# A change to a kernel

A Trainium2 kernel in raw Bass. Each change is traced through the code before it is run; then its result is given, and at the end why.

## The inputs

From the reference program:

~~~python
kernel_name = 'mk_flamingo_gated_d1_seqx_r4_c4e83a'
~~~

The reference program's inputs, by name, type and shape:

~~~text
x: float32 [8, 512, 256]
ctx_1024: float32 [8, 512, 256]
g_xattn: float32 [1]
g_ffn: float32 [1]
L0_xattn_Wq: float32 [256, 256]
L0_xattn_Wk: float32 [256, 256]
L0_xattn_Wv: float32 [256, 256]
L0_xattn_Wo: float32 [256, 256]
L0_ffn_Wg: float32 [256, 8]
L0_ffn_bg: float32 [8]
L0_ffn_W1: float32 [8, 256, 256]
L0_ffn_b1: float32 [8, 256]
L0_ffn_W2: float32 [8, 256, 256]
L0_ffn_b2: float32 [8, 256]
~~~

## The kernel

This version passes the check below. Parts that the changes do not touch are left out, as marked.

~~~python
from contextlib import ExitStack
import concourse.bass as bass
from concourse import mybir
ALU = mybir.AluOpType
ACT = mybir.ActivationFunctionType
AX = mybir.AxisListType
F32 = mybir.dt.float32
BF16 = mybir.dt.bfloat16
I32 = mybir.dt.int32
U32 = mybir.dt.uint32
P = 128
D = 256
KC = D // P
H = 16
EPS = 1e-5
GB = 4
T8 = 8
T_DVE = 4
# ... lines 19 to 26 stand in the diff
    if isinstance(value, int) and value <= 0:
        return
    eng.wait_ge(sem, value)
def wait_apart(eng, sem, value, passed):
    if isinstance(value, int) and value <= 0:
# ... lines 32 to 34 left out
class Steps:
    def __init__(self, eng, sem, call, per_call):
        self.eng, self.sem, self.base, self.per, self.at = eng, sem, call * per_call, per_call, 0
    def then(self, ins, passed=None):
        ins.then_inc(self.sem, 1)
        self.at += 1
        assert self.at <= self.per
        if passed is None:
            self.eng.wait_ge(self.sem, self.base + self.at)
        else:
            wait_apart(self.eng, self.sem, self.base + self.at, passed)
def flamingo_block(nc, x, ctx_t, g_x, g_f, w_qkvo, wg, bg, w1b, w2, b2, consts, out):
    tokens = x.shape[0]
    tiles = tokens // P
    pairs = tiles // 2
    region = tokens + P
    blocks = tiles + E
    x_v = x.rearrange("(p j) d -> p j d", p=P)
    rows = nc.dram_tensor("routed_rows", (E * region + P, ROW), F32).ap()
    with ExitStack() as stack:
        def sb(name, shape, dt=F32):
            return stack.enter_context(nc.sbuf_tensor("sb_" + name, shape, dt))
        def ps(name, shape):
            return stack.enter_context(nc.psum_tensor("ps_" + name, shape, F32))
        def sem(name):
            return stack.enter_context(nc.semaphore(name))
        cst = sb("cst", [P, C_BLK + blocks])
        wt = sb("wt", [P, 4, KC, D])
        wg_sb = sb("wg", [P, KC, E])
        bg_sb = sb("bg", [P, E])
        w2_sb = sb("w2", [P, E, KC, D])
        b2_sb = sb("b2", [P, E, D])
        gates = sb("gates", [P, 2])
        tg = sb("tg", [P, 2])
        tri = sb("tri", [P, P], BF16)
        ones = sb("ones", [P, P], BF16)
        neg_half = sb("neg_half", [P, 2])
        x_sb = sb("x", [P, tiles, D])
        ct = sb("ct", [P, KC, 2, P])
# ... lines 74 to 77 left out
        xn = sb("xn", [P, 2, D])
        xt = sb("xt", [P, KC, 2, P])
        y_q = sb("y_q", [P, 32, H])
        y_k = sb("y_k", [P, 32, H])
# ... lines 82 to 87 stand in the diff
        pe_x = sb("pe_x", [P, 2, 512])
        sm = sb("sm", [P, 2, 32])
        rs = sb("rs", [P, 2, 32])
        rt = sb("rt", [P, 2, 32])
        at = sb("at", [P, 2, GB, 4, H])
        om = sb("om", [P, 2, H, 32])
        cn = sb("cn", [P, 2, H, H])
        ot = sb("ot", [P, KC, 2, P])
        xs = sb("xs", [P, 2, ROW])
        st1 = sb("st1", [P, 2, 6])
        ve1 = sb("ve1", [P, 2])
        x1n = sb("x1n", [P, 2, D])
        x1t = sb("x1t", [P, KC, 2, P])
        lg = sb("lg", [P, 2, E])
# ... lines 102 to 106 left out
        base = sb("base", [P, E])
        rb = sb("rb", [P, 2, E])
        tot = sb("tot", [P, 2, E])
# ... lines 110 to 116 stand in the diff
        cmm = sb("cmm", [P, E, E])
        cum = sb("cum", [P, 2, E])
        org = sb("org", [P, E])
# ... lines 120 to 126 stand in the diff
        ht = [sb(f"ht_{i}", [P, KC, P]) for i in range(2)]
        yo = [sb(f"yo_{i}", [P, D]) for i in range(2)]
        yf = [sb(f"yf_{i}", [P, D]) for i in range(2)]
        tok_i = [sb(f"tok_i_{i}", [P, 1], U32) for i in range(2)]
        tr = [ps(f"tr{i}", [P, 512]) for i in range(2)]
        pr = [ps(f"pr{i}", [P, 512]) for i in range(2)]
# ... lines 133 to 135 left out
        x_in, ct_in = sem("x_in"), sem("ct_in")
        setup_step, consts_ok, zero_ok = sem("setup_step"), sem("consts_ok"), sem("zero_ok")
        tanh_ok = sem("tanh_ok")
        passed_dve, passed_pool = sem("passed_dve"), sem("passed_pool")
        ln_step, ln_var, ln_pow, ln_done = sem("ln_step"), sem("ln_var"), sem("ln_pow"), sem("ln_done")
        xt_done, xt_out = sem("xt_done"), sem("xt_out")
# ... lines 142 to 148 stand in the diff
        at_done, at_out = sem("at_done"), sem("at_out")
        sum_step, rt_done = sem("sum_step"), sem("rt_done")
        av_done = sem("av_done")
        om_done = sem("om_done")
        cn_done, ot_done, ot_out, wo_done = sem("cn_done"), sem("ot_done"), sem("ot_out"), sem("wo_done")
        res_step, res_var, res_pow, res_done = sem("res_step"), sem("res_var"), sem("res_pow"), sem("res_done")
        x1t_done, x1t_out, lg_done = sem("x1t_done"), sem("x1t_out"), sem("lg_done")
        pick_step, oh_done, rank_done = sem("pick_step"), sem("oh_done"), sem("rank_done")
        pos_step, rank_read, pos_done = sem("pos_step"), sem("rank_read"), sem("pos_done")
        routed = sem("routed")
# ... lines 159 to 165 stand in the diff
        stored = [sem(f"stored{i}") for i in range(2)]
        ident = cst[:, C_ID:C_ID + P]
        block = stack.enter_context(nc.Block())
        def slots(eng, pre, slot):
            pre()
            slot(0)
            slot(1)
            with eng.Fori(2, pairs - 1) as k:
                slot(k)
            slot(pairs - 1)
            slot(pairs)
            slot(pairs + 1)
        def has(k, shift):
            return not isinstance(k, int) or 0 <= k + shift < pairs
        def block_slots(eng, slot, skew):
            for b in range(4):
                slot(b, b, 0)
            with eng.Fori(1, blocks // 4 - 1) as turn:
                for q in range(4):
                    slot(4 * turn + q, q, turn)
            for b in range(blocks - 4, blocks + skew):
                slot(b, b % 4, b // 4)
        @block.sync
        def _(sp):
            def pre():
                sp.dma_start(cst[:], consts).then_inc(cst_in, 16)
                sp.dma_start(x_sb[:, 0:2, :], x_v[:, 0:2, :]).then_inc(x_in, 16)
                sp.dma_start(ct[:].rearrange("p a b c -> p (a b c)"), ctx_t[0]).then_inc(ct_in, 16)
                sp.dma_start(wt[:], w_qkvo).then_inc(wt_in, 16)
                sp.dma_start(gates[:, 0:1], g_x.partition_broadcast(P)).then_inc(gate_in, 16)
                sp.dma_start(gates[:, 1:2], g_f.partition_broadcast(P)).then_inc(gate_in, 16)
                sp.dma_start(wg_sb[:], wg).then_inc(gate_in, 16)
                sp.dma_start(bg_sb[:], bg.partition_broadcast(P)).then_inc(gate_in, 16)
            def load(n):
                sp.wait_ge(x_in, 16 * n)
                sp.dma_start(x_sb[:, bass.ds(2 * n, 2), :], x_v[:, bass.ds(2 * n, 2), :]).then_inc(x_in, 16)
                sp.wait_ge(v_done, n)
                sp.dma_start(ct[:].rearrange("p a b c -> p (a b c)"),
# ... lines 204 to 225 stand in the diff
        @block.tensor
# ... lines 227 to 233 stand in the diff
                        last = pe.transpose(tr[0][:, q:q + P], xn[:, s, kc * P:(kc + 1) * P], ident)
                last.then_inc(xt_done, 1)
            def project(src, w, bank, done):
                for s in range(2):
                    for kc in range(KC):
# ... lines 239 to 274 stand in the diff
                wait(pe, sub_done, 2 * n)
                if isinstance(n, int) and n == 0:
                    pe.wait_ge(zero_ok, 1)
                for s in range(2):
                    for g in range(GB):
                        for c in range(4):
                            i = (g * 4 + c) * 2 + s
                            q = s * 512 + g * P
                            last = pe.matmul(s_ps[32 * c:32 * c + H, q:q + P], lhsT=qt[:, i, :],
                                             rhs=kb[:, i, :, :].rearrange("p t j -> p (t j)"),
# ... lines 285 to 300 stand in the diff
                pe.wait_ge(vb_done, n + 1)
                wait(pe, om_done, 2 * n)
                for s in range(2):
                    pe.wait_ge(at_out, 2 * n + s + 1)
                    for g in range(GB):
                        for c in range(4):
                            i = (g * 4 + c) * 2 + s
                            q = s * 512 + g * P
                            last = pe.matmul(o_ps[32 * c:32 * c + H, q:q + P], lhsT=at[:, s, g, c, :],
                                             rhs=vb[:, i, :, :].rearrange("p t h -> p (t h)"),
                                             start=True, stop=True)
                    last.then_inc(av_done, 1)
            def transpose_o(n):
                pe.wait_ge(cn_done, n + 1)
                wait(pe, x1t_out, n)
                for kc in range(KC):
                    for s in range(2):
                        q = (kc * 2 + s) * P
                        last = pe.transpose(tr[1][:, q:q + P],
                                            cn[:, s, 8 * kc:8 * kc + 8, :].rearrange("p h i -> p (h i)"), ident)
                last.then_inc(ot_done, 1)
# ... lines 322 to 335 stand in the diff
                        last = pe.transpose(tr[1][:, q:q + P], x1n[:, s, kc * P:(kc + 1) * P], ident)
                last.then_inc(x1t_done, 1)
# ... lines 338 to 355 stand in the diff
                    scores(k)
                if has(k, -2):
# ... lines 358 to 393 stand in the diff
            def transpose_b(b, i):
                pe.wait_ge(xbn_done, b + 1)
                wait(pe, xbt_out, b - 1)
# ... lines 397 to 410 stand in the diff
                ex = pe.value_load(tab[0:1, 1, bass.ds(b, 1)], min_val=0, max_val=E - 1)
                pe.wait_ge(gelu_done, b + 1)
                wait(pe, yb_done, b - 1)
                for ic in range(KC):
                    last = pe.matmul(o_ps[:, 512 * i:512 * i + D], lhsT=ht[i][:, ic, :],
                                     rhs=w2_sb[:, bass.ds(ex, 1), ic, :].rearrange("p a d -> p (a d)"),
                                     start=(ic == 0), stop=(ic == KC - 1))
                last.then_inc(y_done, 1)
            pe.wait_ge(late_in, 32)
            pe.wait_ge(tab_done, 1)
            transpose_b(0, 0)
            def expert_slot(b, q, turn):
# ... lines 423 to 429 stand in the diff
                    layer2(b - 1, 1 - i)
            block_slots(pe, expert_slot, 1)
        @block.scalar
        def _(act):
            def copy_xt(n):
                act.wait_ge(xt_done, n + 1)
                wait(act, q_done, n)
                act.copy(xt[:].rearrange("p a b c -> p (a b c)"), tr[0][:]).then_inc(xt_out, 1)
            def copy_qt(n):
                act.wait_ge(qt_done, n + 1)
                wait(act, score_done, 2 * n)
                act.copy(qt[:].rearrange("p a b -> p (a b)"), tr[0][:]).then_inc(qt_out, 1)
# ... lines 442 to 460 stand in the diff
            def copy_at(n, s):
# ... lines 462 to 468 stand in the diff
                act.copy(ot[:].rearrange("p a b c -> p (a b c)"), tr[1][:]).then_inc(ot_out, 1)
            def copy_x1t(n):
                act.wait_ge(x1t_done, n + 1)
                wait(act, lg_done, n)
                act.copy(x1t[:].rearrange("p a b c -> p (a b c)"), tr[1][:]).then_inc(x1t_out, 1)
# ... lines 474 to 506 stand in the diff
                known = isinstance(b, int)
                if not known or b < blocks:
                    act.wait_ge(h_done, b + 1)
# ... lines 510 to 516 stand in the diff
            def copy_xbt(b, i):
                act.wait_ge(xbt_done, b + 1)
                wait(act, h_done, b - 1)
                act.copy(xbt[i][:].rearrange("p a b -> p (a b)"), tr[i][:, 0:KC * P]).then_inc(xbt_out, 1)
# ... lines 521 to 523 left out
        def _(dve):
            def norm_x(n):
                step = Steps(dve, ln_step, n, 3)
                dve.wait_ge(x_in, 16 * (n + 1))
                for s in range(2):
                    last = dve.bn_stats(st[:, s, :], x_sb[:, bass.ds(2 * n + s, 1), :].rearrange("p a d -> p (a d)"))
                step.then(last, passed_dve)
                for s in range(2):
                    last = dve.bn_aggr(mv[:, s, :], st[:, s, :])
                step.then(last)
                dve.tensor_scalar(ve[:], mv[:, :, 1], EPS, None, ALU.add).then_inc(ln_var, 1)
                dve.wait_ge(ln_pow, n + 1)
                wait(dve, xt_done, n)
                for s in range(2):
                    last = dve.tensor_scalar(xn[:, s, :], x_sb[:, bass.ds(2 * n + s, 1), :].rearrange("p a d -> p (a d)"),
                                             mv[:, s, 0:1], rstd[:, s:s + 1], ALU.subtract, ALU.mult)
                last.then_inc(ln_done, 1)
                step.then(dve.memset(st[:, 0, 0:1], 0.0))
            def turn_qk(n, done, done_t, y, bank, out_sem):
                dve.wait_ge(done, n + 1)
                wait(dve, done_t, n)
                dve.transpose(y[:].rearrange("p t h -> p h t"),
                              pr[bank][:].rearrange("p (s h i) -> p h s i", s=2, h=H)).then_inc(out_sem, 1)
            def turn_v(n):
                dve.wait_ge(v_done, n + 1)
                wait(dve, vt_done, n)
                dve.transpose(y_v[:].rearrange("p t j -> p j t"),
                              pr[0][:].rearrange("p (s h j) -> p j s h", s=2, h=H)).then_inc(yv_out, 1)
            def spread_k(n):
                dve.wait_ge(kt_out, n + 1)
                wait(dve, score_done, 2 * n)
                for t in range(T_DVE):
                    last = dve.tensor_scalar(kb[:, :, t, :], kt[:], cst[:, C_MASK + t:C_MASK + t + 1], None, ALU.mult)
                last.then_inc(kb_done, 1)
            def shift(n, s):
                dve.wait_ge(score_done, 2 * n + s + 1)
                sv = s_ps[:, 512 * s:512 * (s + 1)].rearrange("p (t j) -> p t j", j=H)
# ... lines 561 to 563 left out
                dve.tensor_tensor(pe_x[:, s, :].rearrange("p (t j) -> p t j", j=H), sv,
                                  mx[:, s, :].unsqueeze(2).broadcast_to([P, 32, H]), ALU.subtract).then_inc(sub_done, 1)
            def sums(n):
                step = Steps(dve, sum_step, n, 2)
                dve.wait_ge(exp_done, 2 * n + 2)
                step.then(dve.tensor_reduce(sm[:], pe_x[:].rearrange("p s (t j) -> p s t j", j=H), AX.X, ALU.add))
                step.then(dve.reciprocal(rs[:], sm[:]))
                wait(dve, cn_done, n)
                dve.transpose(rt[:].rearrange("p s t -> p (s t)"), rs[:].rearrange("p s t -> p (s t)")).then_inc(rt_done, 1)
            def turn_o(n):
                wait(dve, cn_done, n)
                for s in range(2):
                    dve.wait_ge(av_done, 2 * n + s + 1)
                    dve.transpose(om[:, s], o_ps[:, 512 * s:512 * (s + 1)].rearrange("p (t h) -> p h t", h=H)).then_inc(om_done, 1)
            def residual(n):
# ... lines 579 to 585 stand in the diff
                step.then(last, passed_dve)
                for s in range(2):
                    last = dve.bn_aggr(xs[:, s, D:D + 2], st1[:, s, :])
                step.then(last)
                dve.tensor_scalar(ve1[:], xs[:, :, D + 1], EPS, None, ALU.add).then_inc(res_var, 1)
                dve.tensor_copy(xs[:, :, D + 2], cst[:, bass.ds(C_TOK + 2 * n, 2)])
                dve.wait_ge(res_pow, n + 1)
                wait(dve, x1t_done, n)
                for s in range(2):
                    last = dve.tensor_scalar(x1n[:, s, :], xs[:, s, 0:D], xs[:, s, D:D + 1], xs[:, s, D + 1:D + 2],
                                             ALU.subtract, ALU.mult)
                last.then_inc(res_done, 1)
            def wide(ap):
                return ap.unsqueeze(1).broadcast_to([P, 2, E])
            def deep(ap):
                return ap.unsqueeze(2).broadcast_to([P, 2, E])
# ... lines 602 to 608 stand in the diff
                step.then(dve.tensor_reduce(lw[:], le[:], AX.X, ALU.max))
                wait(dve, rank_done, n)
                dve.tensor_tensor(oh[:], le[:], deep(lw[:]), ALU.is_equal)
                dve.tensor_tensor(oh_b[:], le[:], deep(lw[:]), ALU.is_equal).then_inc(oh_done, 1)
# ... lines 613 to 620 stand in the diff
                step.then(dve.tensor_reduce(pos[:], rb[:], AX.X, ALU.add))
                dve.tensor_copy(pos_i[:], pos[:]).then_inc(pos_done, 1)
                step.then(dve.tensor_tensor(base[:], base[:], tot[:, 0, :], ALU.add))
# ... lines 624 to 648 stand in the diff
                step = Steps(dve, setup_step, 0, 2)
                dve.memset(neg_half[:], -0.5)
                dve.memset(xs[:], 0.0)
                dve.memset(ones[:], 1.0)
                dve.memset(pad_row[:], 0.0)
                dve.memset(s_ps[:], 0.0)
                step.then(dve.memset(o_ps[:], 0.0))
                dve.memset(pad_row[:, D + 2:D + 3], 2.0 * tokens)
                dve.wait_ge(cst_in, 16)
                dve.tensor_copy(tri[:], cst[:, C_TRI:C_TRI + P])
                step.then(dve.tensor_copy(base[:], cst[:, C_BASE:C_BASE + E]))
# ... lines 660 to 684 stand in the diff
            step.then(dve.tensor_tensor(cmm[:], nb[:].unsqueeze(1).broadcast_to([P, E, E]),
                                        cst[:, C_TRI8:C_TRI8 + 64].rearrange("p (a b) -> p a b", a=E), ALU.mult))
            step.then(dve.tensor_reduce(cum[:, 0, :], cmm[:], AX.X, ALU.add))
            step.then(dve.tensor_tensor(cum[:, 1, :], cum[:, 0, :], nb[:], ALU.subtract))
            step.then(dve.scalar_tensor_tensor(org[:], cum[:, 1, :], -float(P), cst[:, C_BASE:C_BASE + E], ALU.mult, ALU.add))
            bnum = cst[:, C_BLK:C_BLK + blocks]
# ... lines 691 to 693 left out
            step.then(dve.tensor_tensor(bm[:, 0], be(cum[:, 0, :]), wb, ALU.is_le))
            step.then(dve.tensor_tensor(bm[:, 1], be(cum[:, 1, :]), wb, ALU.is_le))
            step.then(dve.tensor_tensor(bm[:, 1], bm[:, 1], bm[:, 0], ALU.subtract))
            step.then(dve.tensor_tensor(bm[:, 2], bm[:, 1], be(org[:]), ALU.mult))
            step.then(dve.tensor_reduce(br[:, 0:3], bm[:], AX.X, ALU.add))
            dve.tensor_scalar(tab[:, 1, :], br[:, 0, :], float(E - 1), None, ALU.min)
            step.then(dve.tensor_scalar(br[:, 3, :], bnum, float(P), -float(E * region), ALU.mult, ALU.add))
            step.then(dve.tensor_tensor(br[:, 3, :], br[:, 3, :], br[:, 1, :], ALU.mult))
            step.then(dve.tensor_tensor(br[:, 3, :], br[:, 3, :], br[:, 2, :], ALU.add))
            step.then(dve.tensor_scalar(tab[:, 0, :], br[:, 3, :], float(E * region), None, ALU.add))
            dve.sem_inc(tab_done, 1)
            def norm_b(b, q, turn):
                i = q % 2
                dve.wait_ge(xb_in[q], 16 * (turn + 1))
# ... lines 708 to 710 left out
            def finish(b, q, nth):
                i = q % 2
                ex = dve.value_load(tab[0:1, 1, bass.ds(b, 1)], min_val=0, max_val=E - 1)
                dve.wait_ge(y_done, b + 1)
                wait(dve, stored[i], 16 * nth)
                dve.tensor_tensor(yo[i][:], o_ps[:, 512 * i:512 * i + D],
                                  b2_sb[:, bass.ds(ex, 1), :].rearrange("p a d -> p (a d)"), ALU.add).then_inc(yb_done, 1)
                dve.tensor_copy(tok_i[i][:], xb[q][:, D + 2:D + 3])
                dve.wait_ge(yb_done, b + 1)
                dve.scalar_tensor_tensor(yf[i][:], yo[i][:], tg[:, 1:2], xb[q][:, 0:D], ALU.mult, ALU.add).then_inc(yf_done, 1)
# ... lines 721 to 730 left out
        def _(pool):
            def pow_x(n):
                pool.wait_ge(ln_var, n + 1)
                pool.tensor_tensor(rstd[:], ve[:], neg_half[:], ALU.pow).then_inc(ln_pow, 1)
            def pow_x1(n):
                pool.wait_ge(res_var, n + 1)
                pool.tensor_tensor(xs[:, :, D + 1], ve1[:], neg_half[:], ALU.pow).then_inc(res_pow, 1)
            def divide(n):
# ... lines 739 to 741 left out
                for s in range(2):
                    last = pool.tensor_tensor(cn[:, s], om[:, s, :, 0:H],
                                              rt[:, s, 0:H].unsqueeze(1).broadcast_to([P, H, H]), ALU.mult)
                last.then_inc(cn_done, 1)
            def route(n):
                pool.wait_ge(pos_done, n + 1)
                wait_apart(pool, res_done, n + 1, passed_pool)
                for s in range(2):
                    pool.indirect_dma_start(rows, bass.IndirectOffsetOnAxis(ap=pos_i[:, s:s + 1], axis=0),
                                            xs[:, s, :], None).then_inc(routed, 16)
            def slot(k):
                if has(k, -1):
                    divide(k - 1)
                if has(k, -2):
                    route(k - 2)
                if has(k, -1):
                    pow_x1(k - 1)
                if has(k, 2):
                    pow_x(k + 2)
            pool.wait_ge(consts_ok, 1)
            pow_x(0)
            pow_x(1)
            slot(0)
            slot(1)
            with pool.Fori(2, pairs - 2) as k:
# ... lines 767 to 777 stand in the diff
                pool.indirect_dma_start(out, bass.IndirectOffsetOnAxis(ap=tok_i[i][:, 0:1], axis=0),
                                        yf[i][:], None, bounds_check=tokens - 1, oob_is_err=False).then_inc(stored[i], 16)
            block_slots(pool, store, 0)
def kernel(x, ctx_1024, g_xattn, g_ffn, L0_xattn_Wq, L0_xattn_Wk, L0_xattn_Wv, L0_xattn_Wo, L0_ffn_Wg,
# ... lines 782 to 791 left out
    pairs = tiles // 2
    region = tokens + P
    blocks = tiles + E
    def chunked(w):
        return np.moveaxis(w.reshape(w.shape[:-2] + (KC, P, w.shape[-1])), -3, -2)
    ctx_t = a["ctx_1024"].reshape(P, pairs, 2, KC, P).transpose(1, 4, 3, 2, 0).reshape(pairs, P, KC * 2 * P)
    w_qkvo = np.stack([chunked(a[f"L0_xattn_W{n}"].T) for n in "qkvo"], axis=1)
    w1 = chunked(a["L0_ffn_W1"]).reshape(E, P, KC * D)
    b1 = a["L0_ffn_b1"].reshape(E, KC, P).transpose(0, 2, 1)
    w1b = np.concatenate([w1, b1], axis=2)
    w2 = chunked(a["L0_ffn_W2"]).transpose(1, 0, 2, 3)
    p = np.arange(P)
    consts = np.zeros((P, C_BLK + blocks), np.float32)
    consts[:, C_ID:C_ID + P] = np.eye(P)
    consts[:, C_TRI:C_TRI + P] = p[:, None] < p[None, :]
    consts[:, C_MASK:C_MASK + T8] = (p[:, None] // H) == np.arange(T8)[None, :]
# ... lines 808 to 814 stand in the diff
    ins = {
        "x_in": a["x"].reshape(tokens, D), "ctx_in": ctx_t, "gx_in": a["g_xattn"], "gf_in": a["g_ffn"],
        "wqkvo_in": w_qkvo, "wg_in": chunked(a["L0_ffn_Wg"]), "bg_in": a["L0_ffn_bg"], "w1_in_": w1b,
        "w2_in": w2, "b2_in": a["L0_ffn_b2"].reshape(-1), "consts_in": consts,
# ... lines 819 to 822 left out
    out = nc.dram_tensor("out_rows", (tokens, D), F32, kind="ExternalOutput").ap()
# ... lines 824 to 826 left out
~~~

## The check

Each version is built for the chip and then run in the instruction-level simulator with its race detector on. The run must end, and the outputs must be finite and agree with the reference within bounds. A version can fail by a data race, a semaphore race, a deadlock, NaN or inf, wrong values, a read of memory that it has not written, or a refusal by the build. The simulator fills memory that was never written with NaN and refuses most reads of bytes that still belong to an earlier tile.

## Change 1, to the kernel above

~~~diff
--- before.py
+++ after.py
@@ -19,8 +19,7 @@
 E = 8
 ROW = D + 4
 C_ID, C_TRI, C_MASK, C_REV, C_BASE, C_TRI8 = 0, P, 2 * P, 2 * P + 8, 2 * P + 16, 2 * P + 24
-C_LANE = C_TRI8 + 64
-C_TOK = C_LANE + 1
+C_TOK = C_TRI8 + 64
 C_NUM = C_TOK + 32
 C_BLK = C_NUM + 32
 def wait(eng, sem, value):
@@ -82,6 +81,7 @@
         y_v = sb("y_v", [P, 32, H])
         qt = sb("qt", [P, 32, H])
         kt = sb("kt", [P, 32, H])
+        vt = sb("vt", [P, 32, H])
         kb = sb("kb", [P, 32, T8, H])
         vb = sb("vb", [P, 32, T8, H])
         mx = sb("mx", [P, 2, 32])
@@ -110,7 +110,7 @@
         pos = sb("pos", [P, 2])
         pos_i = sb("pos_i", [P, 2], U32)
         pad_row = sb("pad_row", [P, ROW])
-        pad_i = sb("pad_i", [P, E], U32)
+        pad_i = sb("pad_i", [P, E], I32)
         cnt = sb("cnt", [P, E])
         nbm = sb("nbm", [P, E, 32])
         nb = sb("nb", [P, E])
@@ -120,7 +120,7 @@
         bm = sb("bm", [P, 3, blocks, E])
         br = sb("br", [P, 4, blocks])
         tab = sb("tab", [P, 2, blocks], I32)
-        w1_sb = [sb(f"w1_{i}", [P, KC * D + KC]) for i in range(2)]
+        w1_sb = [sb(f"w1_{i}", [P, KC * D + KC]) for i in range(4)]
         xb = [sb(f"xb_{i}", [P, ROW]) for i in range(4)]
         xbn = [sb(f"xbn_{i}", [P, D]) for i in range(2)]
         xbt = [sb(f"xbt_{i}", [P, KC, P]) for i in range(2)]
@@ -142,7 +142,7 @@
         q_done, k_done, v_done = sem("q_done"), sem("k_done"), sem("v_done")
         yq_out, yk_out, yv_out = sem("yq_out"), sem("yk_out"), sem("yv_out")
         qt_done, kt_done, vt_done = sem("qt_done"), sem("kt_done"), sem("vt_done")
-        qt_out, kt_out = sem("qt_out"), sem("kt_out")
+        qt_out, kt_out, vt_out = sem("qt_out"), sem("kt_out"), sem("vt_out")
         kb_done, vb_done = sem("kb_done"), sem("vb_done")
         score_done = sem("score_done")
         max_done, sub_done, exp_done = sem("max_done"), sem("sub_done"), sem("exp_done")
@@ -159,7 +159,7 @@
         pad_done, pad_in = sem("pad_done"), sem("pad_in")
         tab_step, tab_done = sem("tab_step"), sem("tab_done")
         xb_in = [sem(f"xb_in{i}") for i in range(4)]
-        w1_in = [sem(f"w1_in{i}") for i in range(2)]
+        w1_in = [sem(f"w1_in{i}") for i in range(4)]
         xbn_done, xbt_done, xbt_out = sem("xbn_done"), sem("xbt_done"), sem("xbt_out")
         h_done, gelu_done = sem("h_done"), sem("gelu_done")
         y_done, yb_done, yf_done = sem("y_done"), sem("yb_done"), sem("yf_done")
@@ -204,22 +204,26 @@
                              ctx_t[bass.ds(n, 1)].rearrange("a p f -> p (a f)")).then_inc(ct_in, 16)
             pre()
             load(1)
+            sp.wait_ge(consts_ok, 1)
+            sp.dma_start(rows[E * region:E * region + P, :], pad_row[:]).then_inc(pad_in, 16)
             sp.dma_start(w2_sb[:], w2).then_inc(late_in, 16)
             sp.dma_start(b2_sb[:].rearrange("p e d -> p (e d)"), b2.partition_broadcast(P)).then_inc(late_in, 16)
             with sp.Fori(2, pairs) as n:
                 load(n)
+            sp.wait_ge(pad_done, 1)
+            for e in range(E):
+                row = sp.value_load(pad_i[0:1, e:e + 1], min_val=0, max_val=E * region)
+                sp.dma_start(rows[bass.ds(row, P), :], pad_row[:]).then_inc(pad_in, 16)
             sp.wait_ge(tab_done, 1)
             sp.wait_ge(routed, 32 * pairs)
             sp.wait_ge(pad_in, 16 * (E + 1))
             def fetch(b, q, turn):
-                i = q % 2
                 row = sp.value_load(tab[0:1, 0, bass.ds(b, 1)], min_val=0, max_val=E * region)
                 ex = sp.value_load(tab[0:1, 1, bass.ds(b, 1)], min_val=0, max_val=E - 1)
                 wait(sp, yf_done, b - 3)
                 sp.dma_start(xb[q][:], rows[bass.ds(row, P), :]).then_inc(xb_in[q], 16)
-                wait(sp, h_done, b - 1)
-                wait(sp, gelu_done, b - 1)
-                sp.dma_start(w1_sb[i][:], w1b[bass.ds(ex, 1)].rearrange("a p f -> p (a f)")).then_inc(w1_in[i], 16)
+                wait(sp, gelu_done, b - 3)
+                sp.dma_start(w1_sb[q][:], w1b[bass.ds(ex, 1)].rearrange("a p f -> p (a f)")).then_inc(w1_in[q], 16)
             block_slots(sp, fetch, 0)
             for i in range(2):
                 sp.wait_ge(stored[i], 8 * blocks)
@@ -227,7 +231,7 @@
         def _(pe):
             def transpose_x(n):
                 pe.wait_ge(ln_done, n + 1)
-                wait(pe, vb_done, n)
+                wait(pe, qt_out, n)
                 for kc in range(KC):
                     for s in range(2):
                         q = (kc * 2 + s) * P
@@ -239,36 +243,38 @@
                         last = pe.matmul(pr[bank][:, s * D:(s + 1) * D], lhsT=src[:, kc, s, :],
                                          rhs=wt[:, w, kc, :], start=(kc == 0), stop=(kc == KC - 1))
                 last.then_inc(done, 1)
+            def project_k(n):
+                pe.wait_ge(ct_in, 16 * (n + 1))
+                wait(pe, yq_out, n)
+                wait(pe, oh_done, n - 2)
+                project(ct, 1, 1, k_done)
+            def project_v(n):
+                wait(pe, yv_out, n)
+                wait(pe, rank_read, n - 2)
+                project(ct, 2, 0, v_done)
             def project_q(n):
                 pe.wait_ge(xt_out, n + 1)
-                wait(pe, yv_out, n)
-                wait(pe, oh_done, n - 2)
-                project(xt, 0, 0, q_done)
-            def project_k(n):
-                pe.wait_ge(ct_in, 16 * (n + 1))
-                wait(pe, yk_out, n)
-                wait(pe, rank_read, n - 2)
-                project(ct, 1, 1, k_done)
-            def project_v(n):
-                pe.wait_ge(yq_out, n + 1)
-                project(ct, 2, 0, v_done)
+                pe.wait_ge(yk_out, n + 1)
+                project(xt, 0, 1, q_done)
             def transpose_y(y, bank, done):
                 for g in range(GB):
                     last = pe.transpose(tr[bank][:, g * P:(g + 1) * P],
                                         y[:, T8 * g:T8 * (g + 1), :].rearrange("p t h -> p (t h)"), ident)
                 last.then_inc(done, 1)
+            def transpose_k(n):
+                pe.wait_ge(yk_out, n + 1)
+                pe.wait_ge(xt_out, n + 1)
+                transpose_y(y_k, 0, kt_done)
+            def transpose_v(n):
+                pe.wait_ge(yv_out, n + 1)
+                wait(pe, vt_out, n)
+                wait(pe, ot_out, n - 1)
+                transpose_y(y_v, 1, vt_done)
             def transpose_q(n):
                 pe.wait_ge(yq_out, n + 1)
+                pe.wait_ge(kt_out, n + 1)
+                wait(pe, at_out, 2 * n - 1)
                 transpose_y(y_q, 0, qt_done)
-            def transpose_k(n):
-                pe.wait_ge(yk_out, n + 1)
-                wait(pe, at_out, 2 * n - 1)
-                transpose_y(y_k, 1, kt_done)
-            def transpose_v(n):
-                pe.wait_ge(yv_out, n + 1)
-                wait(pe, at_out, 2 * n)
-                pe.wait_ge(qt_out, n + 1)
-                transpose_y(y_v, 0, vt_done)
             def scores(n):
                 pe.wait_ge(qt_out, n + 1)
                 pe.wait_ge(kb_done, 2 * n + 2)
@@ -285,16 +291,14 @@
                                              start=True, stop=True)
                     last.then_inc(score_done, 1)
             def transpose_a(n, more):
-                for s, bank in ((0, 1), (1, 0)):
+                for s in range(2):
                     pe.wait_ge(exp_done, 2 * n + s + 1)
-                    if s == 0:
-                        pe.wait_ge(kt_out, n + 1)
-                    else:
-                        pe.wait_ge(vb_done, n + 1)
-                        if more:
-                            pe.wait_ge(qt_out, n + 2)
+                    if more:
+                        pe.wait_ge((kt_out, vt_out)[s], n + 2)
+                    elif s == 1:
+                        pe.wait_ge(ot_out, n)
                     for g in range(GB):
-                        last = pe.transpose(tr[bank][:, g * P:(g + 1) * P],
+                        last = pe.transpose(tr[s][:, g * P:(g + 1) * P],
                                             pe_x[:, s, g * P:(g + 1) * P], ident)
                     last.then_inc(at_done, 1)
             def values(n):
@@ -322,14 +326,12 @@
             def project_o(n, more):
                 pe.wait_ge(ot_out, n + 1)
                 if more:
-                    pe.wait_ge(yk_out, n + 3)
+                    pe.wait_ge(yv_out, n + 3)
                 wait(pe, rank_read, n)
-                project(ot, 3, 1, wo_done)
-            def transpose_x1(n, more):
+                project(ot, 3, 0, wo_done)
+            def transpose_x1(n, halves):
                 pe.wait_ge(res_done, n + 1)
-                if more:
-                    pe.wait_ge(kt_out, n + 3)
-                wait(pe, at_out, min(2 * n + 3, 2 * pairs) if isinstance(n, int) else 2 * n + 3)
+                pe.wait_ge(at_out, halves)
                 for kc in range(KC):
                     for s in range(2):
                         q = (kc * 2 + s) * P
@@ -338,18 +340,18 @@
             def logits(n, more):
                 pe.wait_ge(x1t_out, n + 1)
                 if more:
-                    pe.wait_ge(yv_out, n + 3)
+                    pe.wait_ge(yq_out, n + 3)
                 wait(pe, oh_done, n)
                 for s in range(2):
                     for kc in range(KC):
-                        last = pe.matmul(pr[0][:, s * E:(s + 1) * E], lhsT=x1t[:, kc, s, :],
+                        last = pe.matmul(pr[1][:, s * E:(s + 1) * E], lhsT=x1t[:, kc, s, :],
                                          rhs=wg_sb[:, kc, :], start=(kc == 0), stop=(kc == KC - 1))
                 last.then_inc(lg_done, 1)
             def ranks(n):
                 pe.wait_ge(oh_done, n + 1)
                 rhs = oh_b[:].rearrange("p s e -> p (s e)")
-                pe.matmul(pr[1][:, 0:2 * E], lhsT=tri[:], rhs=rhs, start=True, stop=True)
-                pe.matmul(pr[1][:, 2 * E:4 * E], lhsT=ones[:], rhs=rhs, start=True, stop=True).then_inc(rank_done, 1)
+                pe.matmul(pr[0][:, 0:2 * E], lhsT=tri[:], rhs=rhs, start=True, stop=True)
+                pe.matmul(pr[0][:, 2 * E:4 * E], lhsT=ones[:], rhs=rhs, start=True, stop=True).then_inc(rank_done, 1)
             def slot(k):
                 more = has(k, 1)
                 if has(k, 0):
@@ -358,36 +360,35 @@
                     ranks(k - 2)
                 if more:
                     transpose_x(k + 1)
+                    project_k(k + 1)
                 if has(k, -1):
                     transpose_o(k - 1)
                 if more:
+                    project_v(k + 1)
+                    transpose_k(k + 1)
                     project_q(k + 1)
-                    project_k(k + 1)
-                    project_v(k + 1)
+                    transpose_v(k + 1)
                 if has(k, -1):
                     project_o(k - 1, more)
+                if has(k, 0):
+                    transpose_a(k, more)
                 if more:
                     transpose_q(k + 1)
-                if has(k, 0):
-                    transpose_a(k, more)
-                if more:
-                    transpose_k(k + 1)
-                    transpose_v(k + 1)
                 if has(k, 0):
                     values(k)
                 if has(k, -1):
-                    transpose_x1(k - 1, more)
+                    transpose_x1(k - 1, 2 * k + 2 if has(k, 0) else 2 * pairs)
                     logits(k - 1, more)
             def pre():
                 pe.wait_ge(cst_in, 16)
                 transpose_x(0)
                 pe.wait_ge(wt_in, 16)
-                project_q(0)
                 project_k(0)
                 project_v(0)
+                transpose_k(0)
+                project_q(0)
+                transpose_v(0)
                 transpose_q(0)
-                transpose_k(0)
-                transpose_v(0)
                 pe.wait_ge(gate_in, 64)
                 pe.wait_ge(consts_ok, 1)
             slots(pe, pre, slot)
@@ -397,14 +398,15 @@
                 for kc in range(KC):
                     last = pe.transpose(tr[i][:, kc * P:(kc + 1) * P], xbn[i][:, kc * P:(kc + 1) * P], ident)
                 last.then_inc(xbt_done, 1)
-            def layer1(b, i, nth):
+            def layer1(b, q, turn):
+                i = q % 2
                 pe.wait_ge(xbt_out, b + 1)
-                pe.wait_ge(w1_in[i], 16 * (nth + 1))
+                pe.wait_ge(w1_in[q], 16 * (turn + 1))
                 wait(pe, gelu_done, b - 1)
                 for ic in range(KC):
                     for kc in range(KC):
                         last = pe.matmul(pr[i][:, ic * P:(ic + 1) * P],
-                                         lhsT=w1_sb[i][:, kc * D + ic * P:kc * D + (ic + 1) * P],
+                                         lhsT=w1_sb[q][:, kc * D + ic * P:kc * D + (ic + 1) * P],
                                          rhs=xbt[i][:, kc, :], start=(kc == 0), stop=(kc == KC - 1))
                 last.then_inc(h_done, 1)
             def layer2(b, i):
@@ -423,7 +425,7 @@
                 i = q % 2
                 known = isinstance(b, int)
                 if not known or b < blocks:
-                    layer1(b, i, 2 * turn + q // 2)
+                    layer1(b, q, turn)
                 if not known or b + 1 < blocks:
                     transpose_b(b + 1, 1 - i)
                 if not known or b > 0:
@@ -442,19 +444,23 @@
             def copy_kt(n):
                 act.wait_ge(kt_done, n + 1)
                 wait(act, kb_done, 2 * n)
-                act.copy(kt[:].rearrange("p a b -> p (a b)"), tr[1][:]).then_inc(kt_out, 1)
-            def spread(dst, src, mask_from, mask_to):
-                for t in range(mask_from, mask_to):
-                    last = act.activation(dst[:, :, t, :], src, ACT.Copy, scale=cst[:, C_MASK + t:C_MASK + t + 1])
+                act.copy(kt[:].rearrange("p a b -> p (a b)"), tr[0][:]).then_inc(kt_out, 1)
+            def copy_vt(n):
+                act.wait_ge(vt_done, n + 1)
+                wait(act, vb_done, n)
+                act.copy(vt[:].rearrange("p a b -> p (a b)"), tr[1][:]).then_inc(vt_out, 1)
+            def spread(dst, src, first):
+                for t in range(first, T8):
+                    last = act.activation(dst[:, :, t, :], src[:], ACT.Copy, scale=cst[:, C_MASK + t:C_MASK + t + 1])
                 return last
             def spread_k(n):
                 wait(act, score_done, 2 * n)
                 act.wait_ge(kt_out, n + 1)
-                spread(kb, kt[:], T_DVE, T8).then_inc(kb_done, 1)
+                spread(kb, kt, T_DVE).then_inc(kb_done, 1)
             def spread_v(n):
-                act.wait_ge(vt_done, n + 1)
                 wait(act, av_done, 2 * n)
-                spread(vb, tr[0][:].rearrange("p (q h) -> p q h", h=H), 0, T8).then_inc(vb_done, 1)
+                act.wait_ge(vt_out, n + 1)
+                spread(vb, vt, 0).then_inc(vb_done, 1)
             def exps(n, s):
                 act.wait_ge(sub_done, 2 * n + s + 1)
                 act.activation(pe_x[:, s, :], pe_x[:, s, :], ACT.Exp, scale=float(H) ** -0.5).then_inc(exp_done, 1)
@@ -462,7 +468,7 @@
                 act.wait_ge(at_done, 2 * n + s + 1)
                 wait(act, av_done, 2 * n)
                 act.copy(at[:, s].rearrange("p g c i -> p (g c) i"),
-                         tr[1 - s][:].rearrange("p (q w) -> p q w", w=32)[:, :, 0:H]).then_inc(at_out, 1)
+                         tr[s][:].rearrange("p (q w) -> p q w", w=32)[:, :, 0:H]).then_inc(at_out, 1)
             def copy_ot(n):
                 act.wait_ge(ot_done, n + 1)
                 wait(act, wo_done, n)
@@ -474,33 +480,34 @@
             def slot(k):
                 more = has(k, 1)
                 if has(k, 0):
+                    spread_v(k)
+                if more:
+                    copy_xt(k + 1)
+                if has(k, 0):
                     exps(k, 0)
-                if more:
-                    copy_xt(k + 1)
                 if has(k, -1):
                     copy_ot(k - 1)
                 if has(k, 0):
                     exps(k, 1)
                 if more:
-                    copy_qt(k + 1)
+                    copy_kt(k + 1)
+                    spread_k(k + 1)
+                    copy_vt(k + 1)
                 if has(k, 0):
                     copy_at(k, 0)
                     copy_at(k, 1)
                 if more:
-                    copy_kt(k + 1)
-                    spread_k(k + 1)
+                    copy_qt(k + 1)
                 if has(k, -1):
                     copy_x1t(k - 1)
-                if more:
-                    spread_v(k + 1)
             def pre():
                 act.wait_ge(gate_in, 64)
                 act.activation(tg[:], gates[:], ACT.Tanh).then_inc(tanh_ok, 1)
                 copy_xt(0)
-                copy_qt(0)
                 copy_kt(0)
                 spread_k(0)
-                spread_v(0)
+                copy_vt(0)
+                copy_qt(0)
             slots(act, pre, slot)
             def expert_slot(b, q, turn):
                 i = q % 2
@@ -510,7 +517,7 @@
                     wait(act, y_done, b - 1)
                     for ic in range(KC):
                         last = act.activation(ht[i][:, ic, :], pr[i][:, ic * P:(ic + 1) * P], ACT.Gelu,
-                                              bias=w1_sb[i][:, KC * D + ic:KC * D + ic + 1])
+                                              bias=w1_sb[q][:, KC * D + ic:KC * D + ic + 1])
                     last.then_inc(gelu_done, 1)
                 if not known or b + 1 < blocks:
                     copy_xbt(b + 1, 1 - i)
@@ -579,7 +586,7 @@
                 step = Steps(dve, res_step, n, 3)
                 dve.wait_ge(wo_done, n + 1)
                 wait(dve, routed, 32 * n)
-                step.then(dve.scalar_tensor_tensor(xs[:, :, 0:D], pr[1][:].rearrange("p (s d) -> p s d", s=2), tg[:, 0:1],
+                step.then(dve.scalar_tensor_tensor(xs[:, :, 0:D], pr[0][:].rearrange("p (s d) -> p s d", s=2), tg[:, 0:1],
                                                    x_sb[:, bass.ds(2 * n, 2), :], ALU.mult, ALU.add))
                 for s in range(2):
                     last = dve.bn_stats(st1[:, s, :], xs[:, s, 0:D])
@@ -602,7 +609,7 @@
             def pick(n):
                 step = Steps(dve, pick_step, n, 5)
                 dve.wait_ge(lg_done, n + 1)
-                step.then(dve.tensor_tensor(lg[:], pr[0][:, 0:2 * E].rearrange("p (s e) -> p s e", s=2), wide(bg_sb[:]), ALU.add))
+                step.then(dve.tensor_tensor(lg[:], pr[1][:, 0:2 * E].rearrange("p (s e) -> p s e", s=2), wide(bg_sb[:]), ALU.add))
                 step.then(dve.tensor_reduce(lm[:], lg[:], AX.X, ALU.max))
                 step.then(dve.tensor_tensor(lg[:], lg[:], deep(lm[:]), ALU.is_equal))
                 step.then(dve.tensor_tensor(le[:], lg[:], wide(cst[:, C_REV:C_REV + E]), ALU.mult))
@@ -613,8 +620,8 @@
             def place(n):
                 step = Steps(dve, pos_step, n, 6)
                 dve.wait_ge(rank_done, n + 1)
-                dve.tensor_copy(tot[:].rearrange("p s e -> p (s e)"), pr[1][:, 2 * E:4 * E])
-                step.then(dve.tensor_tensor(rb[:], pr[1][:, 0:2 * E].rearrange("p (s e) -> p s e", s=2), wide(base[:]), ALU.add))
+                dve.tensor_copy(tot[:].rearrange("p s e -> p (s e)"), pr[0][:, 2 * E:4 * E])
+                step.then(dve.tensor_tensor(rb[:], pr[0][:, 0:2 * E].rearrange("p (s e) -> p s e", s=2), wide(base[:]), ALU.add))
                 dve.sem_inc(rank_read, 1)
                 step.then(dve.tensor_tensor(rb[:, 1, :], rb[:, 1, :], tot[:, 0, :], ALU.add))
                 step.then(dve.tensor_tensor(rb[:], rb[:], oh[:], ALU.mult))
@@ -624,25 +631,26 @@
                 step.then(dve.tensor_tensor(base[:], base[:], tot[:, 1, :], ALU.add))
             def slot(k):
                 more = has(k, 1)
-                if has(k, -1):
-                    turn_o(k - 1)
                 if has(k, 0):
                     shift(k, 0)
                     shift(k, 1)
                 if has(k, -2):
                     place(k - 2)
                 if more:
-                    turn_qk(k + 1, q_done, qt_done, y_q, 0, yq_out)
                     turn_qk(k + 1, k_done, kt_done, y_k, 1, yk_out)
                     turn_v(k + 1)
+                if has(k, 2):
+                    norm_x(k + 2)
+                if more:
+                    turn_qk(k + 1, q_done, qt_done, y_q, 1, yq_out)
                 if has(k, 0):
                     sums(k)
+                if more:
+                    spread_k(k + 1)
                 if has(k, -1):
                     residual(k - 1)
-                if more:
-                    spread_k(k + 1)
-                if has(k, 2):
-                    norm_x(k + 2)
+                if has(k, 0):
+                    turn_o(k)
                 if has(k, -1):
                     pick(k - 1)
             def pre():
@@ -660,25 +668,23 @@
                 dve.sem_inc(zero_ok, 1)
                 dve.sem_inc(consts_ok, 1)
                 norm_x(0)
-                turn_qk(0, q_done, qt_done, y_q, 0, yq_out)
                 turn_qk(0, k_done, kt_done, y_k, 1, yk_out)
                 turn_v(0)
+                turn_qk(0, q_done, qt_done, y_q, 1, yq_out)
+                norm_x(1)
                 spread_k(0)
-                norm_x(1)
                 dve.wait_ge(gate_in, 64)
                 dve.wait_ge(tanh_ok, 1)
-            def slot_(k):
+            pre()
+            slot(0)
+            slot(1)
+            with dve.Fori(2, pairs - 2) as k:
                 slot(k)
-            pre()
-            slot_(0)
-            slot_(1)
-            with dve.Fori(2, pairs - 2) as k:
-                slot_(k)
             for k in range(pairs - 2, pairs + 2):
-                slot_(k)
+                slot(k)
             step = Steps(dve, tab_step, 0, 17)
             step.then(dve.tensor_tensor(cnt[:], base[:], cst[:, C_BASE:C_BASE + E], ALU.subtract))
-            dve.tensor_scalar(pad_i[:], base[:], cst[:, C_LANE:C_LANE + 1], None, ALU.add).then_inc(pad_done, 1)
+            dve.tensor_copy(pad_i[:], base[:]).then_inc(pad_done, 1)
             step.then(dve.tensor_tensor(nbm[:], cnt[:].unsqueeze(2).broadcast_to([P, E, 32]),
                                         cst[:, C_NUM:C_NUM + 32].unsqueeze(1).broadcast_to([P, E, 32]), ALU.is_gt))
             step.then(dve.tensor_reduce(nb[:], nbm[:], AX.X, ALU.add))
@@ -767,11 +773,6 @@
                 slot(k)
             for k in range(pairs - 2, pairs + 2):
                 slot(k)
-            pool.wait_ge(pad_done, 1)
-            for e in range(E):
-                pool.indirect_dma_start(rows, bass.IndirectOffsetOnAxis(ap=pad_i[:, e:e + 1], axis=0),
-                                        pad_row[:], None).then_inc(pad_in, 16)
-            pool.dma_start(rows[E * region:E * region + P, :], pad_row[:]).then_inc(pad_in, 16)
             def store(b, q, turn):
                 i = q % 2
                 wait_apart(pool, yf_done, b + 1, passed_pool)
@@ -808,7 +809,6 @@
     consts[:, C_REV:C_REV + E] = E - np.arange(E)
     consts[:, C_BASE:C_BASE + E] = region * np.arange(E)
     consts[:, C_TRI8:C_TRI8 + E * E] = (np.arange(E)[None, :] <= np.arange(E)[:, None]).reshape(-1)
-    consts[:, C_LANE] = p
     consts[:, C_TOK:C_TOK + tiles] = tiles * p[:, None] + np.arange(tiles)[None, :]
     consts[:, C_NUM:C_NUM + 32] = P * np.arange(32)
     consts[:, C_BLK:C_BLK + blocks] = np.arange(blocks)
~~~

### Trace

**Step 1. The hunks in order.**
- Constants: C_LANE goes, C_TOK becomes C_TRI8 + 64.
- Buffers: `vt` [P,32,16] added; `pad_i` becomes I32; `w1_sb` goes from 2 to 4.
- Semaphores: `vt_out` added; `w1_in` goes from 2 to 4.
- sync: nine pad DMAs arrive from gpsimd; `fetch` indexes `w1_sb[q]` and waits `gelu_done`, b - 3.
- tensor: projections are reordered as k, v, q; q moves to pr[1], v to pr[0], project_o and ranks to pr[0], logits to pr[1]; k and q transposes and transpose_a s=0 use tr[0], v and s=1 use tr[1].
- scalar: `copy_vt` added, `spread_v` moves to the slot's start and reads `vt`, `copy_at` reads tr[s].
- vector: the slot is reordered; `norm_x(k + 2)` moves up to follow turn_v, `turn_o(k)` moves into slot k, and residual, pick and place change banks.
- gpsimd: pads removed; its `slot` is not in the diff.
- host: the lane column is dropped.

**Step 2. Constants and `vt`.** No printed use of C_LANE remains, because the `pad_i` line becomes `dve.tensor_copy(pad_i[:], base[:])`. `copy_vt` writes all 512 columns of `vt`, and `spread_v` waits `vt_out`, n + 1, before reading them. Growth is 2048 B for `vt` and 2 * 514 * 4 = 4112 B for `w1_sb` per partition. The total cannot be formed with lines left out; the growth is small.

**Step 3. Pads on sync.** Is `pad_row` written before its first read? Its two memsets precede the `base` copy, `step.then` waits on that copy, and `sem_inc(consts_ok, 1)` follows; sync waits `consts_ok`, 1. The rows for expert e start at e * region + count with count <= tokens, so 128 rows end within region = tokens + 128. They do not meet routed rows, which lie below count. The increments total 16 * 9, matching `pad_in`, 16 * (E + 1).

**Step 4. `w1_sb[q]`.** Block 4 reuses buffer 0 after `gelu_done` >= 1. The Gelu of block 0 follows `h_done` and reads its own bias, so both readers are finished. Block 4 has turn 1, and layer1 waits `w1_in[0]` >= 32. Closed.

**Step 5. tr banks.** tr[0] in slot k holds x(k+1), k(k+1), a(k,0), q(k+1). The waits are `qt_out` n, then `xt_out` n + 1, then `kt_out` n + 2, then `at_out` 2n - 1, which for n = k + 1 is 2k + 1, exactly the first half of pair k. tr[1] holds o(k-1), v(k+1), a(k,1), x1(k-1). The waits are `x1t_out`, `ot_out`, `vt_out`, and `at_out` 2k + 2. In slot pairs - 1, s=1 waits `ot_out`, n instead, covering copy_ot(pairs - 2). Each write follows the previous reader.

**Step 6. pr banks.** pr[1]: project_k(n) waits `yq_out` n and `oh_done` n - 2; project_q waits `yk_out` n + 1; logits(k-1) waits `yq_out` k + 2. pr[0]: project_v waits `yv_out` n and `rank_read` n - 2; project_o(k-1) waits `yv_out` k + 2; ranks(k-1) in the next slot waits `oh_done` k, raised by pick(k-1), which follows residual(k-1) on vector. These overwrites are ordered.

**Step 7. The scalar order against tensor.** transpose_a(k) with more needs kt and vt of k + 1; scalar issues copy_kt(k+1) and copy_vt(k+1) before copy_at(k). copy_vt(k+1) needs `vb_done` k + 1, given by spread_v(k) at the slot's start. No cycle lies here.

**Step 8. The moved norm_x against gpsimd.** Does `norm_x(k + 2)` now wait for something that vector itself issues later? Inside it stands `dve.wait_ge(ln_pow, n + 1)`. `ln_pow` is raised only by `pow_x(n)` on gpsimd. That engine's slot, untouched, runs divide(k-1), route(k-2), `pow_x1(k - 1)`, then `pow_x(k + 2)`. `pow_x1(n)` begins with `pool.wait_ge(res_var, n + 1)`, and `res_var` is raised only in `residual`. The old vector slot ran residual(k-1) before norm_x(k+2), matching that order. The new one runs norm_x(k+2), turn_q(k+1), sums(k), spread_k(k+1), then residual(k-1).

**Step 9. By hand.** On gpsimd the pre-part gives pow_x(0) and pow_x(1), so `ln_pow` reaches 2. Slot 0: has(0, -1) is false, so pow_x1 is skipped, and pow_x(2) runs once vector's norm_x(2) raises `ln_var` to 3. `ln_pow` is 3, and vector slot 0 passes.

Slot 1 on vector: shift(1,0), shift(1,1), turn_k(2), turn_v(2), then norm_x(3). It raises `ln_var` to 4 and waits `ln_pow` >= 4. Slot 1 on gpsimd: divide(0), then pow_x1(0) waits `res_var` >= 1. The source is residual(0), which stands in vector's slot 1 after norm_x(3). pow_x(3), the only increment that takes `ln_pow` to 4, stands behind pow_x1(0).

Could anything release it? The Trainium skill's architecture page gives each engine its own instruction stream, meeting others only through semaphores, so a blocked wait cannot be overtaken by residual(0) or pow_x(3). No printed line outside `pow_x` and `residual` increments these two. The step is skipped only if has(1, 2) were false, which needs pairs <= 3; consts reserve 32 tile columns, and for a symbolic k in the loop, has is always true, so the same cycle stands there too.

**Step 10. Other places.** norm_x(3) also needs `x_in` 64: load(3) issues the x part before its own `v_done` wait, after load(2)'s wait on `v_done` 2, from project_v(1) in slot 0. That is met, so vector does reach the `ln_pow` wait. turn_o(k) waits `cn_done` k, from divide(k-1), which needs only slot k - 1 results; that is harmless.

**Step 11. Weighing.** Banks, pads and weights appear ordered. The cycle vector norm_x(3) -> pow_x(3) -> pow_x1(0) -> residual(0) -> vector norm_x(3) is certain on every schedule and comes in slot 1, before any routing or output. The forecast is a deadlock.

Verdict before the run: it deadlocks (chance of passing: 3 in 100).

### Result

The version deadlocked.

~~~text
DeadlockException: Deadlock detected!
simulate(): machine quiescent with 7 timeline(s) still parked — deadlock:
  Core 0: DVE waits for PL, PL waits for DVE.
  The program has branches, so an instruction said to be still to come may never run.
  Core 0: DVE is stuck at I-2164 (EventSemaphore, just before kernel.py:545): ln_pow (Sem114) is 3 and must be >= 4. PL I-3029 (TensorTensor, kernel.py:740) would add 1, but comes 1 instruction after I-3027, where PL is stuck; 1 more instruction would add to it.
  Core 0: PL is stuck at I-3027 (TensorTensor, kernel.py:743): res_var (Sem147) is 0 and must be >= 1. DVE I-2195 (TensorScalarPtr, kernel.py:597) would add 1, but comes 21 instructions after I-2164, where DVE is stuck; 4 more instructions would add to it.
  Core 0: PE is stuck at I-887 (EventSemaphore, just before kernel.py:261): yq_out (Sem121) is 2 and must be >= 3. DVE I-2171 (StreamTranspose, kernel.py:552) would add 1, but comes 5 instructions after I-2164, where DVE is stuck; 2 more instructions would add to it.
  Core 0: ACT is stuck at I-1830 (EventSemaphore, just before kernel.py:443): qt_done (Sem124) is 2 and must be >= 3. PE I-891 (Matmult, kernel.py:261) would add 1, but comes 4 instructions after I-887, where PE is stuck; 1 more instruction would add to it.
  Core 0: SP is stuck at I-3215 (FusedRegOps, just before kernel.py:203): v_done (Sem120) is 3 and must be >= 4. PE I-1019 (Matmult, kernel.py:243) would add 1, but comes 109 instructions after I-887, where PE is stuck.
~~~

## Trying a fix

Steps 8 and 9 found this: `ln_pow` stays at 3 of 4 behind `pow_x1`, while `res_var` stays at 0 of 1 behind `norm_x`; PE, ACT and SP only follow. The gpsimd slot must run `pow_x(k + 2)` before `pow_x1(k - 1)`, which keeps the early `norm_x`.

~~~diff
--- before.py
+++ after.py
@@ -761,8 +761,8 @@
                 if has(k, -2):
                     route(k - 2)
+                if has(k, 2):
+                    pow_x(k + 2)
                 if has(k, -1):
                     pow_x1(k - 1)
-                if has(k, 2):
-                    pow_x(k + 2)
             pool.wait_ge(consts_ok, 1)
             pow_x(0)
~~~

The two powers now follow the vector order, norm_x(k+2) before residual(k-1). divide(k-1) needs slot k-1 results, and route(k-2) needs place(k-2), which precedes norm_x, so neither should close a new cycle. No count or buffer changes. The remaining risk is a race or refusal that the deadlock hid, in the moved pads, the four weight buffers or a left-out wait of divide. The bank waits appear ordered, so a pass is likely. Chance of passing: 84 in 100.

The patched version passed the check.

The run confirms the cause and passes on the simulator; the patched version was not run on a chip. The swap cures the fault and keeps the early `norm_x`. It gives up only that `pow_x1(k - 1)` may start before `pow_x(k + 2)`. Moving `norm_x(k + 2)` back behind `residual(k - 1)` would also mend it, but undo that hunk. What the forecast says of `divide` guesses at left-out lines; no hunk was tested alone.

## Why change 1 failed

The rule that decides the case is that the vector and gpsimd queues are strict FIFO, as the Trainium skill's PSUM page states, taken together with the code's order of waits. Before the change `residual(k - 1)` ran ahead of `norm_x(k + 2)`, the order in which gpsimd serves the two powers, and that protected these lines. By that rule a chip would hang too (not run).

The trace in hindsight. The forecast of a deadlock was right. Step 8 decided it by setting the moved `norm_x(k + 2)` against the untouched gpsimd order, and step 9 ran it to the values that the message prints. One detail of step 1 is false: v does not move to pr[0], since `project(ct, 2, 0, v_done)` stands on both sides of the diff; nothing later rests on it.

The statement in step 10 that `divide(k-1)` "needs only slot k - 1 results" rested partly on the left-out start of `divide`. The patched version keeps the same vector order and passed, so `turn_o(k)` and the bank, pad and weight changes cleared in steps 3 to 7 did not fail that check. The message's `v_done` 3 agrees with step 10: sync had got past its `x_in` 64 wait, so vector could reach the `ln_pow` wait.

To carry over. When a reordering moves a block that waits in its middle for another engine's reply, compare the order in which both in-order queues serve their request-and-reply pairs. Run the first slot in which both pairs are active, since earlier slots may skip one of them.
